# A change to a kernel

A Trainium2 kernel in raw Bass for eight cores. Each change is traced through the code before it is run; then its result is given, and at the end why.

## The inputs

From the reference program:

~~~python
kernel_name = 'mk_xattn_ffn_d2_seqx_r4_f62a4c'
~~~

The reference program's inputs, by name, type and shape, before any split over the cores:

~~~text
x: float32 [8, 256, 256]
ctx_1024: float32 [8, 256, 256]
mask_BxSxS2_bf0: bool [8, 256, 256]
L0_xattn_Wq: float32 [256, 256]
L0_xattn_bq: float32 [256]
L0_xattn_Wk: float32 [256, 256]
L0_xattn_bk: float32 [256]
L0_xattn_Wv: float32 [256, 256]
L0_xattn_bv: float32 [256]
L0_xattn_Wo: float32 [256, 256]
L0_xattn_bo: float32 [256]
L0_xattn_rel_k_table: float32 [33, 16]
L0_xattn_rel_v_table: float32 [33, 16]
L0_ffn_W_router: float32 [256, 4]
L0_ffn_W1: float32 [4, 256, 1024]
L0_ffn_b1: float32 [4, 1024]
L0_ffn_Wo: float32 [1024, 256]
L0_ffn_bo: float32 [256]
L0_ffn_ln_gamma: float32 [256]
L0_ffn_ln_beta: float32 [256]
L1_xattn_Wq: float32 [256, 256]
L1_xattn_Wk: float32 [256, 256]
L1_xattn_Wv: float32 [256, 256]
L1_xattn_Wout: float32 [256, 256]
L1_xattn_b_out: float32 [256]
L1_ffn_weight: float32 [256, 256]
~~~

## The kernel

This version passes the check below. Parts that the changes do not touch are left out, as marked.

~~~python
from contextlib import ExitStack
import numpy as np
import concourse.bass as bass
from concourse import mybir
F32 = mybir.dt.float32
BF16 = mybir.dt.bfloat16
U8 = mybir.dt.uint8
ALU = mybir.AluOpType
ACT = mybir.ActivationFunctionType
AX = mybir.AxisListType
NCORES = 8
P = 128
S, D = 256, 256
H = 16
DK = D // H
H8 = H // 2
T = S // P
C = D // P
E, I = 4, 1024
IC = I // P
R = 16
PARTS = 3
MASKED = 1.0e30
LN_EPS = 1e-5
FFN_EPS = 1e-12
BIT_EPS = 1e-8
ROUND = 1.5 * 2.0 ** 23
ROWS = 32
RG = P // ROWS
G = H // RG
STEPS = ROWS - DK
BAND = 2 * R - 1
JB = 3 * R
WIN = ROWS + JB - 1
MARGIN = R - 1
KPAD = MARGIN + S + 2 * R + 1
SCR = P * (WIN + 1)
PASSES = 4
PAIRS = H // 2
N_PAIRS = PASSES * PAIRS
S_RING, W_RING, WT_RING = 3, 3, 6
TILE = (1, 0)
KEYS = (S, S, S, P)
WARM_UP, STAY_WARM = 12, 8
SETUP_PACKS = {
# ... lines 46 to 48 left out
KEY_PACK = dict(wk0=C * D)
KEY_PAD = C * G * P
CONTEXT_PACKS = {
# ... lines 52 to 55 left out
LATE_PACK = dict(wo0=C * D, wr=C * E, wq1=C * D, wo1=C * D, wb=C * D)
LATE_FIRST = C * D + C * E
BLOCKS = S // R
CONSTS = dict(ident=P, mask_q=BLOCKS, step_k=BLOCKS + 1, step_v=T * STEPS, tail_mask=JB - BAND, parity=2, firsts=E)
def offsets(pack, at=0):
    out = {}
    for name, n in pack.items():
        out[name] = (at, n)
        at += n
    return out, at
def heads_of(n):
    layer, hp = n // (2 * PAIRS), n % PAIRS
    if layer == 0:
        g = 2 * (hp // RG)
        return (RG * g + hp % RG, RG * (g + 1) + hp % RG)
    return (2 * hp, 2 * hp + 1)
def wt_slot(n):
    return n + n // RG
ON_SCALAR = (0, 3, 4, 9, 10, 12, 15, 16, 17, 18, 21, 22, 23, 24, 25, 28, 29, 30, 31)
SLOTS_ON_SCALAR = {wt_slot(n) for n in ON_SCALAR}
def copies(slot):
    by_scalar = sum(i in SLOTS_ON_SCALAR for i in range(slot + 1))
    return slot + 1 - by_scalar, by_scalar
ORDER_TABLE = """
# ... lines 80 to 116 left out
    scores 31, probs_T 26, probs_T 27, out1 0, inverse 6, probs_T 28, probs_T 29, x3_stats 0, sums 7
    weigh 6, unload 6, quantise 0, probs_T 30, probs_T 31, inverse 7, unload 7, weigh 7, out1 1
    x3_stats 1, quantise 1, finish 0, bit 0, bit 1, finish 1
"""
ORDER = [(step, int(n)) for step, n in (entry.split() for entry in ORDER_TABLE.replace("\n", ",").split(",") if entry.strip())]
NORM_KIND = {"ffn_stats": 1, "ffn_out": 2, "l1_stats": 3, "x3_stats": 4}
NORM_ORDER = [0, 1] + [T * NORM_KIND[step] + t for step, t in ORDER if step in NORM_KIND]
def norm_count(n):
    return NORM_ORDER.index(n) + 1
def _program(nc, x, mask, consts, packs, late, rows_in, b1, w1_in, wf_in, out):
    with ExitStack() as stack:
        def sb(name, shape, dt=F32):
            return stack.enter_context(nc.sbuf_tensor(name, shape, dt))
        def sem(name):
            return stack.enter_context(nc.semaphore(name))
        def dram(name, shape):
            return nc.dram_tensor(name, shape, F32, kind="Internal").ap()
        const_mem = sb("const_mem", [P, sum(CONSTS.values())])
        const_at, _ = offsets(CONSTS)
        def const(name):
            at, n = const_at[name]
            return const_mem[:, at:at + n]
# ... lines 139 to 147 left out
        for mem, packs_there, at in ((w1_mem, SETUP_PACKS, (E - 1) * C * I), (wf_mem, CONTEXT_PACKS, 0)):
            for pack, cols in packs_there.items():
                where, end = offsets(cols, at)
                setup_at.update({n: mem[:, first:first + size] for n, (first, size) in where.items()})
                pack_at[pack] = mem[:, at:end]
                at = end
        wk0_mem = w1_mem[:, (E - 1) * C * I + C * I - KEY_PAD:]
        def setup(name):
            return setup_at[name]
        def chunks(ap, c=C):
            return ap.rearrange("p (c d) -> p c d", c=c)
# ... lines 159 to 161 left out
        late_at, _ = offsets(LATE_PACK)
        def late_w(name):
            at, n = late_at[name]
            return late_mem[:, at:at + n].rearrange("p (c d) -> p c d", c=C)
        wo0, wr, wq1, wo1, wb = [late_w(n) for n in LATE_PACK]
        b1_sb = sb("b1_sb", [P, E * I // P])
        b1_cut = sb("b1_cut", [P, PARTS, E * I // P], BF16)
        b1_parts = sb("b1_parts", [P, I], BF16)
        rows = sb("rows", [P, 5, D])
        BO0, BF_, GAMMA, BETA, BO1 = range(5)
        wb_bf = sb("wb_bf", [P, C, D], BF16)
        dv = sb("dv", [P, 3, P])
        mxv = sb("mxv", [P, G, P])
        start_mem = sb("start_mem", [P, 2 * C * S])
        rel0 = sb("rel0", [P, C, KPAD, H8])
        rel1 = sb("rel1", [P, C, KPAD, H8])
        w0 = sb("w0", [P, C, KPAD - MARGIN, H8])
        rel = [rel0, rel1]
        probs0, key0 = [w0, rel0], [0, MARGIN]
        probs1 = rel1[:, :, :, :].rearrange("p o k h -> p (o k h)")[:, 0:W_RING * 2 * S].rearrange("p (n i k) -> p n i k", n=W_RING, i=2)
        w0_flat = w0[:, :, :, :].rearrange("p o k h -> p (o k h)")
        rel1_flat = rel1[:, :, :, :].rearrange("p o k h -> p (o k h)")
        late_at1 = W_RING * 2 * S
        x_expert = [m.rearrange("p (e c s) -> p e c s", e=E, c=C) for m in (w0_flat[:, 0:E * C * P], rel1_flat[:, late_at1:late_at1 + E * C * P])]
        late_at1 += E * C * P
        band_T = [m.rearrange("p (m q) -> p m q", m=6) for m in (start_mem[:, 0:6 * P], rel1_flat[:, late_at1:late_at1 + 6 * P])]
        fn_T = [chunks(m) for m in (start_mem[:, 6 * P:8 * P], rel1_flat[:, late_at1 + 6 * P:late_at1 + 8 * P])]
        gelu_T = w0_flat[:, 1024:1024 + IC * P].rearrange("p (i s) -> p i s", i=IC)
        q1 = w0_flat[:, 2048:2048 + T * 2 * C * P].rearrange("p (t a o s) -> p t a o s", t=T, a=2, o=C)
        n2_T = chunks(w0_flat[:, 4096:4096 + C * P])
        oh_T = w0_flat[:, 4096 + C * P:4096 + (C + 1) * P].bitcast(BF16).rearrange("p (t s) -> p t s", t=T)
        k0 = sb("k0", [P, RG, G, S])
        k1 = sb("k1", [P, RG, C, S])
        v0 = sb("v0", [P, T, H, ROWS])
        v1 = sb("v1", [P, T, H, ROWS])
        q_plain, XT = chunks(start_mem[:, 0:C * S]), chunks(start_mem[:, C * S:])
        q0 = sb("q0", [P, G, S])
        band = sb("band", [P, T, C, JB, H8])
        sm = sb("sm", [P, S_RING, 2, S])
        wt = sb("wt", [P, WT_RING, T, 2, P])
        wt_flat = wt[:, :, :, :, :].rearrange("p n k i q -> p (n k i q)")
        step_bk = chunks(wt_flat[:, 0:2 * S], 2)
        mx = sb("mx", [P, PASSES, H])
        sums = sb("sums", [P, PASSES, H])
        inv = sb("inv", [P, H, DK])
        inv_T = sb("inv_T", [P, T, C, P])
        o_ext0 = sb("o_ext0", [P, G, P])
        o_T = sb("o_T", [P, C, P])
        mask_u8 = sb("mask_u8", [P, T, S], U8)
        mask_add = sb("mask_add", [P, T, S])
        def tokens(name):
            return sb(name, [P, T, D])
# ... lines 214 to 216 left out
        k1_plain = N2
        bd, mx_clip, mx_cut = Y[:, 0, :], Y[:, 1, :], X2[:, 0, 0:ROWS]
        wk0_plain = FN
        pack_at["k"] = wk0_plain[:, :, :].rearrange("p c d -> p (c d)")
        NORMS = 5 * T
# ... lines 222 to 229 left out
        PS = stack.enter_context(nc.psum_tensor("PS", [P, 8, 512], F32))
        PT, PO, SIDE_A, SIDE_B = 3, 5, 6, 7
        XT_BANK, Q_BANK, K0_BANK = (3, 7), ((4, 2), (3, 1)), (0, 4)
        K1_BANK, V1_BANK = 0, 1
        OUT = (SIDE_A, SIDE_B)
        CHAIN_A, CHAIN_B = (SIDE_A, 0), (SIDE_B, 1)
        DOWN, N2T, Q1 = ((2, 0), (SIDE_A, 0)), ((PT, 0), (SIDE_A, C * P)), ((PT + 1, 0), (SIDE_B, 0))
        def bank(n):
            return PS[:, n, :]
        def band_scores_in(o):
            return bank(5 + o)[:, 0:D].rearrange("p (r h) -> p r h", h=H8)
        def chosen_in(n):
            return bank(CHAIN_B[n])[:, 0:E * P // 2].bitcast(BF16)
        def onehot_in(n):
            return bank(CHAIN_A[n])[:, 3 * P:3 * P + P // 2].bitcast(BF16)
        def wait_copied(engine, slot):
            for signal, count in zip(wt_sbuf, copies(slot)):
                if count:
                    engine.wait_ge(signal, count)
        def copy_of(n):
            nk = KEYS[n // PAIRS] // P
            return wt[:, n % WT_RING, 0:nk, :, :], bank(PT + wt_slot(n) % 2).rearrange("p (i k q) -> p k i q", i=2, k=T)[:, 0:nk, :, :]
        def part(at, n):
            return PS[:, at[0], at[1]:at[1] + n]
        e_scr = [dram(f"e_scr{t}", (SCR * H,)) for t in range(T)]
        w_scr = [dram(f"w_scr{t}", (SCR * H,)) for t in range(T)]
        def skewed(scr, first=0, last=JB):
            return bass.AP(scr.tensor, first * H8, [[(WIN + 1) * H8, P], [SCR * H8, C], [1, (last - first) * H8]])
        def window(scr, g, first=0, halves=C):
            return bass.AP(scr.tensor, (first * SCR + ROWS * g * WIN + ROWS * g) * H8, [[WIN * H8, ROWS], [SCR * H8, halves], [1, WIN * H8]])
        x_loaded = [sem(f"x_loaded{u}") for u in range(T)]
        const_loaded = sem("const_loaded")
        late_loaded, rows_loaded = [sem(f"late_loaded{i}") for i in range(2)], [sem(f"rows_loaded{i}") for i in range(2)]
        pack_loaded = {n: sem(f"pack_{n}_loaded") for n in (*SETUP_PACKS, "k", *CONTEXT_PACKS)}
        b1_ready, b1_zeroed, b1_split, oh_zeroed = sem("b1_ready"), sem("b1_zeroed"), sem("b1_split"), sem("oh_zeroed")
        b1_loaded, mask_loaded, wf_loaded = sem("b1_loaded"), sem("mask_loaded"), sem("wf_loaded")
        w1_loaded = [sem(f"w1_loaded{half}") for half in range(2)]
        scr_zeroed, stored = [sem(f"scr_zeroed{t}") for t in range(T)], sem("stored")
        band_written = [sem(f"band_written{t}") for t in range(T)]
        rel_loaded = [sem(f"rel_loaded{t}") for t in range(T)]
        w_written = [sem(f"w_written{t}") for t in range(T)]
        band_loaded = [sem(f"band_loaded{t}") for t in range(T)]
        k0_zeroed, k1_zeroed, w0_zeroed, v1_zeroed = [sem(f"k0_zeroed{half}") for half in range(2)], sem("k1_zeroed"), sem("w0_zeroed"), sem("v1_zeroed")
        k1_spread, wk0_zeroed, wk0_padded, steps_spread, ident_cast = sem("k1_spread"), sem("wk0_zeroed"), sem("wk0_padded"), sem("steps_spread"), sem("ident_cast")
        var_ready, rs_ready = sem("var_ready"), sem("rs_ready")
        ones_made = sem("ones_made")
        zeros_made, pool_consts, steps_ready, tables_cut, pool_order, dve_order = sem("zeros_made"), sem("pool_consts"), sem("steps_ready"), sem("tables_cut"), sem("pool_order"), sem("dve_order")
        xn_ready, xT_psum, xT_sbuf = sem("xn_ready"), sem("xT_psum"), sem("xT_sbuf")
        q1_sbuf = sem("q1_sbuf")
        q_psum, q_sbuf, qr_psum, band_copied, tail_made = sem("q_psum"), sem("q_sbuf"), sem("qr_psum"), sem("band_copied"), sem("tail_made")
        step_bk_made, bd_ready, mx_ready, qx_psum, q0_ready = sem("step_bk_made"), sem("bd_ready"), sem("mx_ready"), sem("qx_psum"), sem("q0_ready")
        k0_ready = [sem(f"k0_ready{half}") for half in range(2)]
        k0_psum, v0_psum, v0_ready = sem("k0_psum"), sem("v0_psum"), sem("v0_ready")
        k1_psum, k1_ready, v1_psum, v1_ready = sem("k1_psum"), sem("k1_ready"), sem("v1_psum"), sem("v1_ready")
        wscale_ready = sem("wscale_ready")
        abs_made, wb_ready, xb_ready, mask_ready = sem("abs_made"), sem("wb_ready"), sem("xb_ready"), sem("mask_ready")
        scores_psum, scored, exped, wt_psum, weighed = [sem(n) for n in ("scores_psum", "scored", "exped", "wt_psum", "weighed")]
        wt_sbuf = [sem("wt_sbuf_by_vector"), sem("wt_sbuf_by_scalar")]
        inv_ready, unloaded = sem("inv_ready"), sem("unloaded")
# ... lines 289 to 297 left out
        def of_tile(u):
            return slice(TILE[u] * P, (TILE[u] + 1) * P)
        def tile(ap, u):
            return ap[of_tile(u), :]
        def windows(u, origin):
            for g in range(RG):
                k = TILE[u] * P + ROWS * g - origin
                yield g, slice(ROWS * g, ROWS * (g + 1)), slice(k, k + WIN)
        @block.sync
        def _(sp):
            def load_pack(n):
                sp.dma_start(pack_at[n], packs[n]).then_inc(pack_loaded[n], 16)
            sp.dma_start(X[:, 0, :], tile(x, 0)).then_inc(x_loaded[0], 16)
            sp.dma_start(const_mem[:, :], consts).then_inc(const_loaded, 16)
            for n in ("q", "c", "k"):
                load_pack(n)
            def zero_scratch(u):
                sp.dma_start(skewed(e_scr[u], JB, WIN + 1), v1[:, 0, :, :].rearrange("p h d -> p (h d)")).then_inc(scr_zeroed[u], 16)
            sp.wait_ge(v1_zeroed, 1)
            zero_scratch(0)
            zero_scratch(1)
            for n in ("w", "v", "r"):
                load_pack(n)
            sp.dma_start(b1_sb[:, :], b1.rearrange("e (c i) -> (e c) i", i=E * I // P)).then_inc(b1_loaded, 16)
            for u in range(T):
                sp.wait_ge(zeros_made, C + u)
                sp.wait_ge(scr_zeroed[u], 16)
                sp.wait_ge(band_written[u], 16)
                for g, queries, keys in list(windows(u, 0))[:RG if u else RG // 2]:
                    sp.dma_start(rel[u][queries, :, keys, :].rearrange("p o k h -> p o (k h)"), window(e_scr[u], g)).then_inc(rel_loaded[u], 16)
            for u in range(T):
                sp.dma_start(mask_u8[:, u, :], tile(mask, u)).then_inc(mask_loaded, 16)
            for step, u in ORDER:
                if step == "unload" and u < 2 * T and u % 2 == 1:
                    t = u // 2
                    sp.wait_ge(exped, PAIRS * (t + 1))
                    for g, queries, keys in windows(t, MARGIN - key0[t]):
                        sp.dma_start(window(w_scr[t], g), probs0[t][queries, :, keys, :].rearrange("p o k h -> p o (k h)")).then_inc(w_written[t], 16)
                    sp.wait_ge(w_written[t], 16 * RG)
                    sp.dma_start(band[:, t, :, :, :].rearrange("p o j h -> p o (j h)"), skewed(w_scr[t])).then_inc(band_loaded[t], 16)
                elif step == "keys1":
                    sp.wait_ge(k1_ready, 1)
                    sp.wait_ge(k1_zeroed, 1)
                    for r in range(RG):
                        own = slice(ROWS * r, ROWS * (r + 1))
                        sp.dma_start(k1[own, r, :, :], k1_plain[own, :, :]).then_inc(k1_spread, 16)
                elif step == "b1":
                    sp.wait_ge(b1_zeroed, 1)
                    for i in range(PARTS):
                        sp.wait_ge(b1_split, 2 * i + 1)
                        sp.dma_start(b1_parts[ROWS * i:ROWS * i + E, :], b1_cut[:, i, :]).then_inc(b1_ready, 16)
                elif step == "finish":
                    sp.wait_ge(out_ready, u + 1)
                    sp.dma_start(tile(out, u), N2[:, u, :]).then_inc(stored, 16)
            sp.wait_ge(stored, 16 * T)
        @block.gpsimd
        def _(pool):
            Gp = nc.gpsimd
            def deviation(n):
                pool.wait_ge(var_ready, norm_count(n))
                Gp.tensor_tensor(rs[:, n:n + 1], rs[:, n:n + 1], minus_half[:, :], ALU.pow).then_inc(rs_ready, 1)
            Gp.memset(ones[:, :], 1.0).then_inc(ones_made, 1)
            Gp.memset(minus_half[:, :], -0.5).then_inc(ones_made, 1)
            Gp.memset(wk0_mem, 0.0).then_inc(wk0_zeroed, 1)
            Gp.memset(k0[:, 2:RG, :, :], 0.0).then_inc(k0_zeroed[1], 1)
            Gp.memset(w0[:, :, S:, :], 0.0).then_inc(w0_zeroed, 1)
            pool.wait_ge(ones_made, 2)
            for u in range(T):
                deviation(u)
            pool.wait_ge(xn_ready, T)
            Gp.memset(rel0[:, 0, :, :], 0.0).then_inc(zeros_made, 1)
            pool.wait_ge(pack_loaded["k"], 16)
            pool.wait_ge(wk0_zeroed, 1)
            Gp.tensor_copy(wk0_mem.rearrange("p (n d) -> p n d", d=ROWS)[:, :, 0:DK], wk0_plain[:, :, :].rearrange("p c (h d) -> p (c h) d", d=DK)).then_inc(wk0_padded, 1)
            pool.wait_ge(const_loaded, 16)
            Gp.tensor_copy(step_mem[:, :].rearrange("p (m i) -> p m i", i=R), step_blocks.unsqueeze(2).broadcast_to([P, BLOCKS + 1, R])).then_inc(steps_spread, 1)
            Gp.tensor_copy(ident_bf[:, :], ident).then_inc(ident_cast, 1)
            Gp.memset(rel0[:, 1, :, :], 0.0).then_inc(zeros_made, 1)
            Gp.memset(rel1[:, :, :, :], 0.0).then_inc(zeros_made, 1)
            def load_expert(e, half):
                at = slice(half * I // 2, (half + 1) * I // 2)
                pool.dma_start(w1[:, e, :, at], w1_in[e][:, at].rearrange("(c p) i -> p c i", p=P)).then_inc(w1_loaded[half], 16)
            Gp.memset(k1[:, :, :, :], 0.0).then_inc(k1_zeroed, 1)
            pool.wait_ge(pack_loaded["r"], 16)
            dv_cut = setup("dv_plus").rearrange("p (j d) -> p j d", j=3)
            Gp.tensor_tensor(dv_cut, dv_cut, setup("dv_minus").unsqueeze(1).broadcast_to([P, 3, DK]), ALU.subtract).then_inc(tables_cut, 1)
            Gp.tensor_scalar(setup("mxv_minus"), setup("mxv_minus"), setup("mxv_sign"), None, ALU.mult).then_inc(tables_cut, 1)
            pool.wait_ge(tables_cut, 2)
            Gp.tensor_tensor(setup("mxv_plus"), setup("mxv_plus"), setup("mxv_minus"), ALU.add).then_inc(tables_cut, 1)
            pool.wait_ge(tables_cut, 3)
            Gp.tensor_tensor(dv[:, :, :].rearrange("p j (h d) -> p j h d", h=H8), dv_cut.unsqueeze(2).broadcast_to([P, 3, H8, DK]),
                             setup("of_head_v").unsqueeze(1).unsqueeze(3).broadcast_to([P, 3, H8, DK]), ALU.mult).then_inc(pool_consts, 1)
            Gp.tensor_tensor(mxv[:, :, :].rearrange("p g (h d) -> p g h d", h=H8), setup("mxv_plus").rearrange("p (g d) -> p g d", g=G).unsqueeze(2).broadcast_to([P, G, H8, DK]),
                             setup("of_head_x").rearrange("p (g h) -> p g h", g=G).unsqueeze(3).broadcast_to([P, G, H8, DK]), ALU.mult).then_inc(pool_consts, 1)
            pool.wait_ge(rel_loaded[0], 16 * RG)
            for e in range(E - 1):
                load_expert(e, 0)
            pool.wait_ge(k0_ready[0], RG)
            pool.wait_ge(k0_ready[1], 2 * RG)
            pool.wait_ge(q0_ready, 2)
            pool.wait_ge(pool_consts, 2)
            load_expert(E - 1, 0)
            pool.dma_start(late_mem[:, 0:LATE_FIRST], late[:, 0:LATE_FIRST]).then_inc(late_loaded[0], 16)
            pool.dma_start(rows[:, 0, :], rows_in[0:D].partition_broadcast(P)).then_inc(rows_loaded[0], 16)
            Gp.tensor_copy(v0[:, :, :, DK:ROWS], step_v.unsqueeze(2).broadcast_to([P, T, H, STEPS])).then_inc(steps_ready, 1)
            Gp.memset(b1_parts[:, :], 0.0).then_inc(b1_zeroed, 1)
            Gp.memset(oh[:, :], 0.0).then_inc(oh_zeroed, 1)
            pool.wait_ge(b1_loaded, 16)
            for i in range(PARTS):
                Gp.tensor_copy(b1_cut[:, i, :], b1_sb[:, :]).then_inc(b1_split, 1)
                if i + 1 < PARTS:
                    pool.wait_ge(b1_split, 2 * i + 1)
                    Gp.tensor_tensor(b1_sb[:, :], b1_sb[:, :], b1_cut[:, i, :], ALU.subtract).then_inc(b1_split, 1)
                    pool.wait_ge(b1_split, 2 * i + 2)
            pool.wait_ge(mask_loaded, 16 * T)
            Gp.tensor_scalar(mask_add[:, :, :], mask_u8[:, :, :], MASKED, None, ALU.mult).then_inc(pool_order, 1)
            pool.wait_ge(pool_order, 1)
            for u in range(T):
                Gp.affine_select(out=mask_add[:, u, :], in_=mask_add[:, u, :], compare_op=ALU.is_ge, fill=MASKED,
                                 base=TILE[u] * P, pattern=[[-1, S]], channel_multiplier=1).then_inc(mask_ready, 1)
            pool.wait_ge(rows_loaded[0], 16)
            pool.wait_ge(xn_ready, T)
            Gp.tensor_tensor(XB[:, :, :], X[:, :, :], rows[:, BO0:BO0 + 1, :].broadcast_to([P, T, D]), ALU.add).then_inc(xb_ready, 1)
            pool.wait_ge(band_loaded[0], 16)
            for e in range(E):
                load_expert(e, 1)
            pool.dma_start(rows[:, 1:, :].rearrange("p r d -> p (r d)"), rows_in[D:].partition_broadcast(P)).then_inc(rows_loaded[1], 16)
            def add_row(dst, src, row, t):
                return Gp.tensor_tensor(dst[:, t, :], src[:, t, :], rows[:, row, :], ALU.add)
            for step, t in ORDER:
                if step in NORM_KIND:
                    deviation(T * NORM_KIND[step] + t)
                    if step == "x3_stats":
                        n = T * NORM_KIND[step] + t
                        pool.wait_ge(rs_ready, norm_count(n))
                        Gp.tensor_scalar(rs127[:, t:t + 1], rs[:, n:n + 1], 127.0, None, ALU.mult).then_inc(rs_scaled, 1)
                elif step == "rel_v" and t == 1:
                    pool.wait_ge(band_loaded[1], 16)
                    pool.wait_ge(v0_psum, 1)
                    pool.wait_ge(k1_psum, 1)
# ... lines 438 to 446 left out
                elif step == "l1_in":
                    pool.wait_ge(n2_ready, t + 1)
                    add_row(XB2, X2, BO1, t).then_inc(xb2_ready, 1)
                elif step == "quantise" and t == 0:
                    pool.wait_ge(scale_ready, 1)
                    pool.wait_ge(rs_scaled, 1)
# ... lines 453 to 458 left out
        def _(act):
            A = nc.scalar
            def copy(dst, src):
                return A.activation(dst, src, ACT.Copy)
            act.dma_start(X[:, 1, :], tile(x, 1)).then_inc(x_loaded[1], 16)
            for u in range(T):
# ... lines 465 to 470 left out
            for t in range(T):
# ... lines 472 to 476 left out
                for o in range(C):
                    act.wait_ge(qr_psum, C * t + o + 1)
                    copy(band[:, t, o, 0:BAND, :], band_scores_in(o)[:, 0:BAND, :]).then_inc(band_copied, 1)
                if t == 1:
                    act.wait_ge(zeros_made, C)
                    act.wait_ge(scr_zeroed[0], 16)
                    act.wait_ge(band_written[0], 16)
                    for g, queries, keys in list(windows(0, 0))[RG // 2:]:
                        act.dma_start(rel[0][queries, :, keys, :].rearrange("p o k h -> p o (k h)"), window(e_scr[0], g)).then_inc(rel_loaded[0], 16)
                act.wait_ge(band_copied, C * (t + 1))
                act.wait_ge(tail_made, C * (t + 1))
                act.dma_start(skewed(e_scr[t]), band[:, t, :, :, :].rearrange("p o j h -> p o (j h)")).then_inc(band_written[t], 16)
            for half in range(2):
                act.wait_ge(k0_zeroed[half], 1)
            act.wait_ge(k0_psum, 2)
            for r in range(RG):
                own = slice(ROWS * r, ROWS * (r + 1))
                for g in range(2, G):
                    A.activation(k0[own, r, g, :], chunks(bank(K0_BANK[1]))[own, g - 2, :], ACT.Identity, bias=setup("bk")[own, g:g + 1]).then_inc(k0_ready[1], 1)
            for step, n in ORDER:
                if step == "scores":
                    a = n // PAIRS
                    act.wait_ge(scored, n + 1)
                    if n == 0:
                        act.wait_ge(w0_zeroed, 1)
                    if n - W_RING >= T * PAIRS:
                        act.wait_ge(wt_psum, wt_slot(n - W_RING) + 1)
                    for i, h in enumerate(heads_of(n)):
                        nk = KEYS[a]
                        dst = probs0[a][:, h // H8, key0[a]:key0[a] + S, h % H8] if a < T else probs1[:, n % W_RING, i, 0:nk]
                        ins = A.activation(dst, sm[:, n % S_RING, i, 0:nk], ACT.Exp, bias=mx[:, a, h:h + 1], scale=-1.0,
                                           accum_out=sums[:, a, h:h + 1])
                    ins.then_inc(exped, 1)
                elif step == "probs_T" and n in ON_SCALAR:
                    act.wait_ge(wt_psum, wt_slot(n) + 1)
                    if n >= WT_RING:
                        act.wait_ge(weighed, (n - WT_RING) // RG + 1)
                    copy(*copy_of(n)).then_inc(wt_sbuf[1], 1)
                elif step == "keys1":
                    act.wait_ge(k1_psum, 1)
                    copy(k1_plain[:, :, :], chunks(bank(K1_BANK))).then_inc(k1_ready, 1)
                elif step == "values1":
# ... lines 519 to 532 left out
                elif step == "gelu":
# ... lines 534 to 537 left out
                    A.activation(gelu_T[:, half * 4:half * 4 + 4, :], bank(SIDE_A + half).rearrange("p (i s) -> p i s", i=4), ACT.Gelu).then_inc(gelu_done, 1)
                elif step == "bit" and n == 0:
                    act.wait_ge(aT_psum, n + 1)
                    copy(chunks(a_qT[n]), bank(OUT[n])[:, 0:P].bitcast(BF16).rearrange("p (c s) -> p c s", c=C)).then_inc(aT_sbuf, 1)
# ... lines 542 to 545 left out
        def _(dve):
            V = nc.vector
            done = [0]
            def after(ins):
                done[0] += 1
                ins.then_inc(dve_order, 1)
                dve.wait_ge(dve_order, done[0])
            def norm_stats(src, n):
                after(V.bn_stats(st6[:, n, :], src))
                V.memset(gate[:, n:n + 1], 0.0)
                after(V.bn_aggr(mv[:, n, :], st6[:, n, :]))
                V.tensor_scalar(rs[:, n:n + 1], mv[:, n, 1:2], FFN_EPS if n // T == NORM_KIND["ffn_out"] else LN_EPS, None, ALU.add).then_inc(var_ready, 1)
            def normed(dst, src, n):
                dve.wait_ge(rs_ready, norm_count(n))
                return V.tensor_scalar(dst, src, mv[:, n, 0:1], rs[:, n:n + 1], ALU.subtract, ALU.mult)
            V.memset(v1[:, :, :, :], 0.0).then_inc(v1_zeroed, 1)
            V.memset(k0[:, 0:2, :, :], 0.0).then_inc(k0_zeroed[0], 1)
# ... lines 563 to 569 left out
            V.scalar_tensor_tensor(out=bd.rearrange("p (r h) -> p r h", h=H8), in0=setup("relk").unsqueeze(2).broadcast_to([P, 2 * R, H8]), scalar=setup("relk_first"),
                                   in1=of_head.unsqueeze(1).broadcast_to([P, 2 * R, H8]), op0=ALU.subtract, op1=ALU.mult).then_inc(bd_ready, 1)
            after(V.tensor_tensor(mx_cut, setup("clip_last"), setup("clip_first"), ALU.subtract))
            V.tensor_tensor(mx_clip.rearrange("p (h d) -> p h d", h=H8), mx_cut.unsqueeze(1).broadcast_to([P, H8, ROWS]),
                            of_head.unsqueeze(2).broadcast_to([P, H8, ROWS]), ALU.mult).then_inc(mx_ready, 1)
            for u in range(T):
                dve.wait_ge(q_psum, C * u + 2)
                V.tensor_scalar(q_plain[:, 1, of_tile(u)], bank(Q_BANK[u][1])[:, 0:P], setup("bq")[:, 1:2], None, ALU.add).then_inc(q1_sbuf, 1)
            def clipped(u):
                dve.wait_ge(const_loaded, 16)
                for o in range(C):
                    dve.wait_ge(band_copied, C * u + o + 1)
                    last = band_scores_in(o)[:, BAND:BAND + 1, :]
                    V.tensor_tensor(band[:, u, o, BAND:JB, :], last.broadcast_to([P, JB - BAND, H8]),
                                    tail_mask.unsqueeze(2).broadcast_to([P, JB - BAND, H8]), ALU.mult).then_inc(tail_made, 1)
            clipped(0)
            for half in range(2):
                dve.wait_ge(k0_zeroed[half], 1)
            for half in range(2):
                if half == 0:
                    dve.wait_ge(k0_psum, 1)
                    dve.wait_ge(step_bk_made, 1)
                    for r in range(RG):
                        own = slice(ROWS * r, ROWS * (r + 1))
                        V.tensor_tensor(k0[own, r, 0:2, :], chunks(bank(K0_BANK[0]))[own, :, :], step_bk[own, :, :], ALU.add).then_inc(k0_ready[0], 1)
                        if r == 1:
                            clipped(1)
                dve.wait_ge(qx_psum, half + 1)
                V.tensor_tensor(q0[:, 2 * half:2 * half + 2, :].rearrange("p g (m i) -> p g m i", i=R), bank((7, 3)[half]).rearrange("p (g m i) -> p g m i", g=2, i=R),
                                mask_q.unsqueeze(1).unsqueeze(3).broadcast_to([P, 2, BLOCKS, R]), ALU.mult).then_inc(q0_ready, 1)
            def ternary_weight():
                dve.wait_ge(wscale_ready, 1)
                after(V.reciprocal(wsum[:, 1:2], wscale[:, :]))
                after(V.tensor_scalar(wb, wb, wsum[:, 1:2], ROUND, ALU.mult, ALU.add))
                after(V.tensor_scalar(wb, wb, -ROUND, 1.0, ALU.add, ALU.min))
                V.tensor_scalar(wb_bf[:, :, :], wb, -1.0, None, ALU.max).then_inc(wb_ready, 1)
            for step, n in ORDER:
                if step == "scores":
# ... lines 608 to 615 left out
                    if n >= S_RING:
                        dve.wait_ge(exped, n - S_RING + 1)
                    V.memset(gate[:, NORMS + n:NORMS + n + 1], 0.0)
                    for i, h in enumerate(heads_of(n)):
                        added = rel[u][:, h // H8, MARGIN:MARGIN + S, h % H8] if a < T else mask_add[:, u, 0:nk]
                        ins = V.tensor_tensor_reduce(out=sm[:, n % S_RING, i, 0:nk], in0=bank(n % S_RING)[:, i * S:i * S + nk], in1=added, scale=1.0,
                                                     scalar=3.0e38, op0=ALU.add, op1=ALU.min, accum_out=mx[:, a, h:h + 1])
                    ins.then_inc(scored, 1)
                elif step == "values0":
                    dve.wait_ge(v0_psum, 1)
# ... lines 626 to 631 left out
                elif step == "sums":
                    a, own = n // 2, slice(n % 2 * H8, (n % 2 + 1) * H8)
                    dve.wait_ge(exped, RG * (n + 1))
                    after(V.reciprocal(sums[:, a, own], sums[:, a, own]))
                    if n >= 2:
                        dve.wait_ge(wt_psum, (n - 1) * (RG + 1))
                    each = sums[:, a, own].unsqueeze(2).broadcast_to([P, H8, DK])
                    if a < T:
                        V.tensor_copy(inv[:, own, :], each).then_inc(inv_ready, 1)
                    else:
                        V.scalar_tensor_tensor(out=inv[:, own, :], in0=mx[:, a, own].unsqueeze(2).broadcast_to([P, H8, DK]), scalar=0.5 * MASKED,
# ... lines 643 to 647 left out
                elif step == "unload":
                    a, half = n // 2, n % 2
                    dve.wait_ge(weighed, n + 1)
                    if a < T:
                        own = slice(TILE[a] * P // R, (TILE[a] + 1) * P // R)
                        V.tensor_tensor(o_ext[a][:, 2 * half:2 * half + 2, :].rearrange("p g (m i) -> p g m i", i=R),
                                        bank(PO)[:, 2 * half * P:(2 * half + 2) * P].rearrange("p (g m i) -> p g m i", g=2, i=R),
                                        mask_q[:, own].unsqueeze(1).unsqueeze(3).broadcast_to([P, 2, P // R, R]), ALU.mult).then_inc(unloaded, 1)
                    else:
                        wait_copied(dve, (n + 1) * (RG + 1) - 1)
# ... lines 658 to 661 left out
                elif step == "band_T":
                    dve.wait_ge(band_loaded[n], 16)
                    V.tensor_tensor(band[:, n, :, BAND:JB, :], band[:, n, :, BAND:JB, :],
                                    tail_mask.unsqueeze(1).unsqueeze(3).broadcast_to([P, C, JB - BAND, H8]), ALU.mult).then_inc(tail_masked, 1)
                elif step == "rel_v":
                    dve.wait_ge(rel_psum, n + 1)
# ... lines 668 to 754 left out
        def _(pe):
            TE = nc.tensor
            def accumulate(dst, pairs, **kw):
                for i, (lhsT, rhs) in enumerate(pairs):
                    ins = TE.matmul(dst, lhsT, rhs, start=i == 0, stop=i == len(pairs) - 1, **kw)
                return ins
            def keep_warm(free_bank, products):
                for _ in range(products):
                    TE.matmul(bank(free_bank)[:, 0:P], ones[:, :].broadcast_to([P, P]), ones[:, :].broadcast_to([P, P]), start=True, stop=True)
# ... lines 764 to 777 left out
            def band_scores(u):
                pe.wait_ge(q_sbuf, u + 1)
                pe.wait_ge(q1_sbuf, u + 1)
                if u:
                    pe.wait_ge(band_copied, C)
                    pe.wait_ge(tail_made, C)
                for o in range(C):
                    TE.matmul(bank(5 + o)[:, 0:D], q_plain[:, o, of_tile(u)], bd, start=True, stop=True).then_inc(qr_psum, 1)
# ... lines 786 to 788 left out
            def keys0(half):
                for gg in range(2):
                    g = 2 * half + gg
                    ins = accumulate(bank(K0_BANK[half])[:, gg * S:(gg + 1) * S], [(wk0[:, c, g * P:(g + 1) * P], ctxT[:, c, :]) for c in range(C)] + [(ident_bf[:, :], step_k)] * half)
                ins.then_inc(k0_psum, 1)
# ... lines 794 to 796 left out
            def extended_queries(half):
                for gg in range(2):
                    ins = TE.matmul(bank((7, 3)[half])[:, gg * S:(gg + 1) * S], mx_clip[:, gg * P:(gg + 1) * P], q_plain[:, half, :], start=True, stop=True)
                ins.then_inc(qx_psum, 1)
# ... lines 801 to 804 left out
            extended_queries(1)
            def values(dst, w):
                for kt in range(T):
                    ins = accumulate(dst[:, kt * D:(kt + 1) * D], [(ctxT[:, c, kt * P:(kt + 1) * P], w[:, c, :]) for c in range(C)])
                return ins
            for step, n in ORDER:
                if step == "scores":
                    a = n // PAIRS
                    u, nk = a % T, KEYS[a]
                    if n == 0:
                        pe.wait_ge(q0_ready, 1)
                        pe.wait_ge(k0_ready[0], RG)
                    elif n == RG:
                        pe.wait_ge(q0_ready, 2)
                        pe.wait_ge(k0_ready[1], 2 * RG)
                    elif n == T * PAIRS:
                        pe.wait_ge(k1_spread, 16 * RG)
                        pe.wait_ge(x_expert_ready, C * T)
                        pe.wait_ge(ohT_sbuf, T)
                    if n % PAIRS == 0 and a >= T:
                        pe.wait_ge(q1_ready, u + 1)
                    if n >= S_RING:
                        pe.wait_ge(scored, n - S_RING + 1)
                    for i, h in enumerate(heads_of(n)):
                        if a < T:
                            q, k = q0[:, h // RG, of_tile(u)], k0[:, h % RG, h // RG, :]
                        else:
                            q, k = q1[:, u, h % 2, h // H8, :], k1[:, h % H8 // 2, h // H8, 0:nk]
                        ins = TE.matmul(bank(n % S_RING)[:, i * S:i * S + nk], q, k, start=True, stop=True)
                    ins.then_inc(scores_psum, 1)
                elif step == "values0":
# ... lines 836 to 839 left out
                elif step == "keys1":
                    pe.wait_ge(pack_loaded["v"], 16)
                    pe.wait_ge(scored, T * PAIRS)
                    for o in range(C):
                        ins = accumulate(bank(K1_BANK)[:, o * S:(o + 1) * S], [(wk1[:, c, o * P:(o + 1) * P], ctxT[:, c, :]) for c in range(C)])
                    ins.then_inc(k1_psum, 1)
                elif step == "values1":
                    pe.wait_ge(pack_loaded["v"], 16)
                    pe.wait_ge(scored, T * PAIRS)
                    values(bank(V1_BANK), wv1).then_inc(v1_psum, 1)
                elif step == "probs_T":
                    a = n // PAIRS
                    slot = wt_slot(n)
                    pe.wait_ge(exped, n + 1)
                    if slot >= 2:
                        wait_copied(pe, slot - 2)
                    elif slot == 1:
                        pe.wait_ge(k0_ready[1], 2 * RG)
                    for i, h in enumerate(heads_of(n)):
                        for kt in range(KEYS[a] // P):
                            src = probs0[a][:, h // H8, key0[a] + kt * P:key0[a] + (kt + 1) * P, h % H8] if a < T else probs1[:, n % W_RING, i, kt * P:(kt + 1) * P]
                            ins = TE.transpose(bank(PT + slot % 2)[:, (i * T + kt) * P:(i * T + kt + 1) * P], src, ident)
                    ins.then_inc(wt_psum, 1)
                elif step == "weigh":
                    a, half = n // 2, n % 2
                    wait_copied(pe, wt_slot(RG * n + RG - 1))
                    if n == 0:
                        pe.wait_ge(v0_ready, 1)
                        pe.wait_ge(steps_ready, 1)
                    else:
                        pe.wait_ge(unloaded, n)
                    nk = KEYS[a] // P
                    for i in range(2):
                        for kt in range(nk):
                            for r in range(RG):
                                pair = RG * n + r
                                h = heads_of(pair)[i]
                                g = h // RG if a < T else half
                                v = (v0 if a < T else v1)[:, kt, h, :]
                                first, last = kt == 0 and (a < T or i == 0), kt == nk - 1 and (a < T or i == 1)
                                ins = TE.matmul(bank(PO)[ROWS * r:ROWS * (r + 1), g * P:(g + 1) * P], v, wt[:, pair % WT_RING, kt, i, :],
                                                start=first, stop=last, skip_group_check=True)
                    ins.then_inc(weighed, 1)
                elif step == "inverse":
# ... lines 884 to 887 left out
                elif step == "band_T":
# ... lines 889 to 892 left out
                    for m in range(6):
                        o, j = m // 3, m % 3
                        dst = bank(CHAIN_A[n])[:, m * P:(m + 1) * P] if m < 4 else bank(CHAIN_B[n])[:, (m - 4) * P:(m - 3) * P]
                        ins = TE.transpose(dst, band[:, n, o, R * j:R * (j + 1), :].rearrange("p j h -> p (j h)"), ident)
                    ins.then_inc(bandT_psum, 1)
                elif step == "rel_v":
# ... lines 899 to 935 left out
                elif step == "down":
                    pe.wait_ge(wf_loaded, 16)
                    if n == 0:
                        pe.wait_ge(scored, T * PAIRS)
                    pe.wait_ge(gelu_done, n + 1)
                    for i in range(n % 2 * IC // 2, (n % 2 + 1) * IC // 2):
# ... lines 942 to 960 left out
                elif step == "out1":
# ... lines 962 to 966 left out
                    if n == 1:
                        pe.wait_ge(scored, N_PAIRS)
                        keep_warm(2, STAY_WARM)
                elif step == "bit":
# ... lines 971 to 978 left out
def image(a):
    return np.ascontiguousarray(a.reshape(-1, P, a.shape[1]).transpose(1, 0, 2).reshape(P, -1))
# ... lines 981 to 993 left out
def kernel(**inputs):
# ... lines 995 to 999 left out
    def zeros(*shape):
        return np.zeros(shape, np.float32)
# ... lines 1002 to 1037 left out
    for core in range(NCORES):
        own = {"x": np.ascontiguousarray(w["x"][core]), "mask": np.ascontiguousarray(w["mask_BxSxS2_bf0"][core])}
# ... lines 1040 to 1044 left out
    def given(n):
        a = maps[0][f"in_{n}"]
        return nc.dram_tensor(f"in_{n}", a.shape, mybir.dt.from_np(a.dtype), kind="ExternalInput").ap()
    result = nc.dram_tensor("out", (S, D), F32, kind="ExternalOutput").ap()
# ... lines 1049 to 1053 left out
~~~

## The check

Each version is built for the chip and then run in the instruction-level simulator with its race detector on. The run must end, and the outputs must be finite and agree with the reference within bounds. A version can fail by a data race, a semaphore race, a deadlock, NaN or inf, wrong values, a read of memory that it has not written, or a refusal by the build. The simulator fills memory that was never written with NaN and refuses most reads of bytes that still belong to an earlier tile.

## Change 1, to the kernel above

~~~diff
--- before.py
+++ after.py
@@ -175,11 +175,11 @@
         start_mem = sb("start_mem", [P, 2 * C * S])
         rel0 = sb("rel0", [P, C, KPAD, H8])
         rel1 = sb("rel1", [P, C, KPAD, H8])
-        w0 = sb("w0", [P, C, KPAD - MARGIN, H8])
+        w0 = sb("w0", [P, C, H8, KPAD - MARGIN])
         rel = [rel0, rel1]
-        probs0, key0 = [w0, rel0], [0, MARGIN]
+        probs0, key0 = [w0, rel0[:, :, :, :].rearrange("p o k h -> p (o k h)").rearrange("p (o h k) -> p o h k", o=C, h=H8)], [0, MARGIN]
         probs1 = rel1[:, :, :, :].rearrange("p o k h -> p (o k h)")[:, 0:W_RING * 2 * S].rearrange("p (n i k) -> p n i k", n=W_RING, i=2)
-        w0_flat = w0[:, :, :, :].rearrange("p o k h -> p (o k h)")
+        w0_flat = w0[:, :, :, :].rearrange("p o h k -> p (o h k)")
         rel1_flat = rel1[:, :, :, :].rearrange("p o k h -> p (o k h)")
         late_at1 = W_RING * 2 * S
         x_expert = [m.rearrange("p (e c s) -> p e c s", e=E, c=C) for m in (w0_flat[:, 0:E * C * P], rel1_flat[:, late_at1:late_at1 + E * C * P])]
@@ -197,6 +197,10 @@
         q_plain, XT = chunks(start_mem[:, 0:C * S]), chunks(start_mem[:, C * S:])
         q0 = sb("q0", [P, G, S])
         band = sb("band", [P, T, C, JB, H8])
+        CUT = (RG - 1) * ROWS + WIN
+        k1_flat, band_flat = k1[:, :, :, :].rearrange("p r c s -> p (r c s)"), band[:, :, :, :, :].rearrange("p t o j h -> p (t o j h)")
+        cut = [[m.rearrange("p (k h) -> p k h", h=H8) for m in (first[:, 0:CUT * H8], second)] for first, second in (
+            (k1_flat, band_flat[:, 0:CUT * H8]), (rel1_flat, rel1_flat[:, CUT * H8:2 * CUT * H8]))]
         sm = sb("sm", [P, S_RING, 2, S])
         wt = sb("wt", [P, WT_RING, T, 2, P])
         wt_flat = wt[:, :, :, :, :].rearrange("p n k i q -> p (n k i q)")
@@ -267,6 +271,7 @@
         scr_zeroed, stored = [sem(f"scr_zeroed{t}") for t in range(T)], sem("stored")
         band_written = [sem(f"band_written{t}") for t in range(T)]
         rel_loaded = [sem(f"rel_loaded{t}") for t in range(T)]
+        cut_made, margin_zeroed = [sem(f"cut_made{t}") for t in range(T)], sem("margin_zeroed")
         w_written = [sem(f"w_written{t}") for t in range(T)]
         band_loaded = [sem(f"band_loaded{t}") for t in range(T)]
         k0_zeroed, k1_zeroed, w0_zeroed, v1_zeroed = [sem(f"k0_zeroed{half}") for half in range(2)], sem("k1_zeroed"), sem("w0_zeroed"), sem("v1_zeroed")
@@ -328,12 +333,14 @@
             for u in range(T):
                 sp.dma_start(mask_u8[:, u, :], tile(mask, u)).then_inc(mask_loaded, 16)
             for step, u in ORDER:
-                if step == "unload" and u < 2 * T and u % 2 == 1:
-                    t = u // 2
-                    sp.wait_ge(exped, PAIRS * (t + 1))
-                    for g, queries, keys in windows(t, MARGIN - key0[t]):
-                        sp.dma_start(window(w_scr[t], g), probs0[t][queries, :, keys, :].rearrange("p o k h -> p o (k h)")).then_inc(w_written[t], 16)
-                    sp.wait_ge(w_written[t], 16 * RG)
+                if step == "unload" and u < 2 * T:
+                    t, o = u // 2, u % 2
+                    sp.wait_ge(cut_made[t], o + 1)
+                    for g in range(RG):
+                        sp.dma_start(window(w_scr[t], g, o, 1), cut[t][o][ROWS * g:ROWS * (g + 1), ROWS * g:ROWS * g + WIN, :].rearrange("p k h -> p (k h)").unsqueeze(1)).then_inc(w_written[t], 16)
+                    if o == 0:
+                        continue
+                    sp.wait_ge(w_written[t], 16 * RG * C)
                     sp.dma_start(band[:, t, :, :, :].rearrange("p o j h -> p o (j h)"), skewed(w_scr[t])).then_inc(band_loaded[t], 16)
                 elif step == "keys1":
                     sp.wait_ge(k1_ready, 1)
@@ -360,7 +367,7 @@
             Gp.memset(minus_half[:, :], -0.5).then_inc(ones_made, 1)
             Gp.memset(wk0_mem, 0.0).then_inc(wk0_zeroed, 1)
             Gp.memset(k0[:, 2:RG, :, :], 0.0).then_inc(k0_zeroed[1], 1)
-            Gp.memset(w0[:, :, S:, :], 0.0).then_inc(w0_zeroed, 1)
+            Gp.memset(w0[:, :, :, S:], 0.0).then_inc(w0_zeroed, 1)
             pool.wait_ge(ones_made, 2)
             for u in range(T):
                 deviation(u)
@@ -377,7 +384,6 @@
             def load_expert(e, half):
                 at = slice(half * I // 2, (half + 1) * I // 2)
                 pool.dma_start(w1[:, e, :, at], w1_in[e][:, at].rearrange("(c p) i -> p c i", p=P)).then_inc(w1_loaded[half], 16)
-            Gp.memset(k1[:, :, :, :], 0.0).then_inc(k1_zeroed, 1)
             pool.wait_ge(pack_loaded["r"], 16)
             dv_cut = setup("dv_plus").rearrange("p (j d) -> p j d", j=3)
             Gp.tensor_tensor(dv_cut, dv_cut, setup("dv_minus").unsqueeze(1).broadcast_to([P, 3, DK]), ALU.subtract).then_inc(tables_cut, 1)
@@ -400,6 +406,15 @@
             pool.dma_start(late_mem[:, 0:LATE_FIRST], late[:, 0:LATE_FIRST]).then_inc(late_loaded[0], 16)
             pool.dma_start(rows[:, 0, :], rows_in[0:D].partition_broadcast(P)).then_inc(rows_loaded[0], 16)
             Gp.tensor_copy(v0[:, :, :, DK:ROWS], step_v.unsqueeze(2).broadcast_to([P, T, H, STEPS])).then_inc(steps_ready, 1)
+            def cut_band(t, o):
+                k = TILE[t] * P - MARGIN + key0[t]
+                pool.wait_ge(exped, PAIRS * t + RG * (o + 1))
+                Gp.tensor_copy(cut[t][o], probs0[t][:, o, :, k:k + CUT].rearrange("p h k -> p k h")).then_inc(cut_made[t], 1)
+            pool.wait_ge(w0_zeroed, 1)
+            pool.wait_ge(band_written[0], 16)
+            pool.wait_ge(band_written[1], 16)
+            cut_band(0, 0)
+            cut_band(0, 1)
             Gp.memset(b1_parts[:, :], 0.0).then_inc(b1_zeroed, 1)
             Gp.memset(oh[:, :], 0.0).then_inc(oh_zeroed, 1)
             pool.wait_ge(b1_loaded, 16)
@@ -418,6 +433,14 @@
             pool.wait_ge(rows_loaded[0], 16)
             pool.wait_ge(xn_ready, T)
             Gp.tensor_tensor(XB[:, :, :], X[:, :, :], rows[:, BO0:BO0 + 1, :].broadcast_to([P, T, D]), ALU.add).then_inc(xb_ready, 1)
+            pool.wait_ge(scored, PAIRS)
+            Gp.memset(probs0[1][:, :, :, 0:MARGIN], 0.0).then_inc(margin_zeroed, 1)
+            pool.wait_ge(w_written[0], 16 * RG * C)
+            Gp.memset(k1[:, :, :, :], 0.0).then_inc(k1_zeroed, 1)
+            pool.wait_ge(margin_zeroed, 1)
+            pool.wait_ge(scored, T * PAIRS)
+            cut_band(1, 0)
+            cut_band(1, 1)
             pool.wait_ge(band_loaded[0], 16)
             for e in range(E):
                 load_expert(e, 1)
@@ -503,7 +526,7 @@
                         act.wait_ge(wt_psum, wt_slot(n - W_RING) + 1)
                     for i, h in enumerate(heads_of(n)):
                         nk = KEYS[a]
-                        dst = probs0[a][:, h // H8, key0[a]:key0[a] + S, h % H8] if a < T else probs1[:, n % W_RING, i, 0:nk]
+                        dst = probs0[a][:, h // H8, h % H8, key0[a]:key0[a] + S] if a < T else probs1[:, n % W_RING, i, 0:nk]
                         ins = A.activation(dst, sm[:, n % S_RING, i, 0:nk], ACT.Exp, bias=mx[:, a, h:h + 1], scale=-1.0,
                                            accum_out=sums[:, a, h:h + 1])
                     ins.then_inc(exped, 1)
@@ -857,7 +880,7 @@
                         pe.wait_ge(k0_ready[1], 2 * RG)
                     for i, h in enumerate(heads_of(n)):
                         for kt in range(KEYS[a] // P):
-                            src = probs0[a][:, h // H8, key0[a] + kt * P:key0[a] + (kt + 1) * P, h % H8] if a < T else probs1[:, n % W_RING, i, kt * P:(kt + 1) * P]
+                            src = probs0[a][:, h // H8, h % H8, key0[a] + kt * P:key0[a] + (kt + 1) * P] if a < T else probs1[:, n % W_RING, i, kt * P:(kt + 1) * P]
                             ins = TE.transpose(bank(PT + slot % 2)[:, (i * T + kt) * P:(i * T + kt + 1) * P], src, ident)
                     ins.then_inc(wt_psum, 1)
                 elif step == "weigh":
~~~

### Trace

1. The hunks, in order.
 - `w0` becomes `[P, C, H8, 289]`. `probs0[1]` becomes a `(o h k)` view of `rel0` with k = 304. `w0_flat` follows the new order.
 - `CUT`, `k1_flat`, `band_flat` and `cut[t][o]` are added as aliases in `k1`, `band` and `rel1`.
 - Semaphores `cut_made[0..1]` and `margin_zeroed` are added.
 - SP at `unload` 0..3 stores one half of `w_scr[t]` from `cut`. The `w_written` target becomes 16·RG·C.
 - Pool: the `w0` tail memset is re-indexed; the `k1` memset moves later; `cut_band` runs four times; a margin memset of `rel0` is added.
 - ACT exp and PE transpose address `probs0` with h before k.

2. Sizes. WIN = 32+48-1 = 79, CUT = 96+79 = 175, and CUT·H8 = 1400 elements. `k1` has 4·2·256 = 2048 per partition, `band` has 2·2·48·8 = 1536, and `rel1` has 2·304·8 = 4864, needing 2800. All fit. `w0` stays at 2·8·289 = 4624, and its highest visible alias, `oh_T`, ends at 4096+256+128 = 4480. No SBUF tensor is added.

3. Does `cut_band` read the right keys?
 - For t = 0, TILE = 1 and key0 = 0, so k = 128-15 = 113 and the slice is 113..287. Exp fills 0..255, and `Gp.memset(w0[:, :, :, S:], 0.0)` fills 256..288.
 - For t = 1, TILE = 0 and key0 = 15, so k = 0 and the slice is 0..174. The margin memset fills 0..14; exp fills 15..270. The stale tail 271..303, which holds old `rel0` data under a different index order, is never reached.
 - The origins equal the old `windows(t, MARGIN - key0[t])`.

4. Are all heads of half o written by then? `heads_of(0..3)` gives heads 0-3 and 4-7; pairs 4..7 give 8-15. `PAIRS * t + RG * (o + 1)` is 4, 8, 12, 16, which matches. Pool also waits for `w0_zeroed` and `margin_zeroed`. Closed by those waits.

5. The copy is a Pool `tensor_copy`, SBUF to SBUF in F32, with partition in dim 0 and source `p k h` steps 1 and 289 (t = 0) or 304 (t = 1). It is a legal operand. Each partition is read and written by its own core, and a strided inner read only costs time.

6. The store. For group g, source rows 32g..32g+31 and keys 32g..32g+78 give `[32, 1, 632]`. `window(w_scr[t], g, o, 1)` has shape `[32][1][632]`, offset by o·SCR·H8. Row r of group g starts at 80·32g+79r, and `skewed` reads at 80·(32g+r), so it reads positions r..r+47, at most 78. The last group ends at key 96+79 = 175. Values and bounds agree.

7. Counts. Each t issues 2·4 DMAs of 16, so `w_written[t]` ends at 128. Both waits (SP before the `band` load, Pool before the `k1` memset for t = 0) ask for 128, the full total, so partial completions cannot satisfy them. `cut_made[t]` is incremented twice by the Pool queue, which the Trainium skill describes as strict FIFO per core with completion over all eight cores; the first wait, at 1, precedes half 0's store.

8. `cut[0][1]` lies in `band` 0..1399, covering band[0] and part of band[1]. Prior users are the ACT copies, DVE tails and the two stores to `e_scr`. Pool waits for both `band_written[t]`, and each of those stores follows `band_copied` and `tail_made`. Next writer: the `skewed(w_scr[0])` load, after `w_written[0]` reaches 128, so the cut has been read. The load into band[1] comes later on SP and also after that wait. Closed.

9. `cut[0][0]` lies in `k1`. Its memset now follows `w_written[0]` = 128, and the spread DMAs wait for `k1_zeroed`. No earlier printed access to `k1` remains. Closed.

10. `cut[1]` lies in `rel1` 0..2799. DVE reads `rel1` as the added term for pairs 8..15; `pool.wait_ge(scored, T * PAIRS)` closes that. Does exp 16 overwrite it too early? `probs1` slot 1 is elements 512..1023, inside `cut[1][0]`, and ACT waits only for `scored` 17. PE's scores 16 waits for `x_expert_ready` = 4, which by its use covers tile 1's expert input. That input follows tile 1's relative values, `band_T` 1, `band_loaded[1]` and therefore `w_written[1]` = 128. The middle links are partly left out, but `band_T` visibly starts with `band_loaded[n]`. `x_expert[1]` and `band_T[1]`, overlapping `cut[1][1]`, sit behind the same load.

11. The margin memset against its neighbours. It overwrites old `rel0` bytes after `scored` = 8, the last DVE read for tile 0. It may run beside exp 8..15 in the same tensor, but those write k 15..270 of each head and the memset writes 0..14. PE reads begin at 15. Bytes are disjoint. Exp 8 itself waits for `scored` 9, so it cannot overtake the reads either.

12. `w0` reuse by `x_expert[0]`, `gelu_T` and `q1`: does Pool's cut finish first? These hold tile-0 results needing `band_loaded[0]`, behind `w_written[0]` and `cut_made[0]`. Ordered as far as the printed lines show.

13. Can the longer waits deadlock?
 - Pool's first cuts need exped 8, while `steps_ready`, needed by weigh 0, is issued ahead of them. `pool_consts` and `q0_ready` are also earlier.
 - An SP `b1` step needs `b1_split`, which Pool reaches after exped 8 with no SP step of the loop required.
 - The `k1` memset needs SP's unload 1; an SP `keys1` ahead of unload 1 would form a cycle.
 - Pool's own ORDER loop, with the deviations, now starts after exped 16 instead of after `band_loaded[0]`. A DVE or PE step before scores 15 that needs `rs_ready` for `ffn_stats` 0 would form a cycle too.

14. The deciding ORDER lines are left out. What is printed: `keys1` on PE waits for `scored` = 16, so it stands after scores 15. Unload 1 belongs to pairs 4..7. Tile 0's norm stands behind two DMA round trips after unload 1, and the Trainium skill puts each at about 2 µs fixed. An order placing `keys1` before unload 1, or a tile-0 norm consumer before scores 15, is not shown. The suspicion remains open but without support.

15. Other changed uses: exp and transpose both index `h // H8, h % H8, k`, consistent with the writers. ACT still waits for `w0_zeroed` at n = 0. Three more semaphores are added; the total cannot be formed, but the visible list is below the 256 on the core, of which some are reserved.

16. Weighing. No data fault appears in the printed code. The riskiest new access is `cut[1]` over `probs1`, closed by `pe.wait_ge(x_expert_ready, C * T)` through the `band` load. The residual risk is a cycle through the unseen ORDER at Pool's wait for exped 16, then an unseen user of the aliased bytes. The forecast is a pass.

Verdict before the run: it passes the check (chance of passing: 75 in 100).

### Result

The version passed the check.

## Why change 1 passed

A near version failed with a data race:

~~~text
RaceCondition: Serialization hazard (Pool instruction with Q7 core 2 reading SBUF partitions 32-47 then Pool instruction with Q7 core 0 reading SBUF partitions 32-47): the earlier instruction is Pool instruction #30 and engine Pool is only synchronized with Pool instructions through #23 when the current instruction issues; two Q7 cores both reading, or both writing, the same 16 SBUF partitions at the same time can corrupt data and hang the Pool engine (seen on trn2 hardware). Make the Pool engine wait for the earlier instruction's completion before it issues the current one.
Earlier instruction:
[cut]
~~~

From that version to this one (the hunks that bear on the fault; 2 others are left out):

~~~diff
--- before.py
+++ after.py
@@ -193,5 +193,4 @@
         k0 = sb("k0", [P, RG, G, S])
         k1 = sb("k1", [P, RG, C, S])
-        cut = k1[:, :, :, :].rearrange("p r c s -> p (r c s)")[:, 0:C * WIN * H8].rearrange("p (o k h) -> p o k h", o=C, h=H8)
         v0 = sb("v0", [P, T, H, ROWS])
         v1 = sb("v1", [P, T, H, ROWS])
@@ -199,4 +198,8 @@
         q0 = sb("q0", [P, G, S])
         band = sb("band", [P, T, C, JB, H8])
+        CUT = (RG - 1) * ROWS + WIN
+        k1_flat, band_flat = k1[:, :, :, :].rearrange("p r c s -> p (r c s)"), band[:, :, :, :, :].rearrange("p t o j h -> p (t o j h)")
+        cut = [[m.rearrange("p (k h) -> p k h", h=H8) for m in (first[:, 0:CUT * H8], second)] for first, second in (
+            (k1_flat, band_flat[:, 0:CUT * H8]), (rel1_flat, rel1_flat[:, CUT * H8:2 * CUT * H8]))]
         sm = sb("sm", [P, S_RING, 2, S])
         wt = sb("wt", [P, WT_RING, T, 2, P])
@@ -331,10 +334,12 @@
                 sp.dma_start(mask_u8[:, u, :], tile(mask, u)).then_inc(mask_loaded, 16)
             for step, u in ORDER:
-                if step == "unload" and u < 2 * T and u % 2 == 1:
-                    t = u // 2
-                    for g, queries, _ in windows(t, MARGIN - key0[t]):
-                        sp.wait_ge(cut_made[t], RG + g + 1)
-                        sp.dma_start(window(w_scr[t], g), cut[queries, :, :, :].rearrange("p o k h -> p o (k h)")).then_inc(w_written[t], 16)
-                    sp.wait_ge(w_written[t], 16 * RG)
+                if step == "unload" and u < 2 * T:
+                    t, o = u // 2, u % 2
+                    sp.wait_ge(cut_made[t], o + 1)
+                    for g in range(RG):
+                        sp.dma_start(window(w_scr[t], g, o, 1), cut[t][o][ROWS * g:ROWS * (g + 1), ROWS * g:ROWS * g + WIN, :].rearrange("p k h -> p (k h)").unsqueeze(1)).then_inc(w_written[t], 16)
+                    if o == 0:
+                        continue
+                    sp.wait_ge(w_written[t], 16 * RG * C)
                     sp.dma_start(band[:, t, :, :, :].rearrange("p o j h -> p o (j h)"), skewed(w_scr[t])).then_inc(band_loaded[t], 16)
                 elif step == "keys1":
@@ -403,9 +408,10 @@
             Gp.tensor_copy(v0[:, :, :, DK:ROWS], step_v.unsqueeze(2).broadcast_to([P, T, H, STEPS])).then_inc(steps_ready, 1)
             def cut_band(t, o):
+                k = TILE[t] * P - MARGIN + key0[t]
                 pool.wait_ge(exped, PAIRS * t + RG * (o + 1))
-                for g in range(RG):
-                    own, k = slice(ROWS * g, ROWS * (g + 1)), TILE[t] * P + ROWS * g - MARGIN + key0[t]
-                    Gp.tensor_copy(cut[own, o, :, :], probs0[t][own, o, :, k:k + WIN].rearrange("p h k -> p k h")).then_inc(cut_made[t], 1)
+                Gp.tensor_copy(cut[t][o], probs0[t][:, o, :, k:k + CUT].rearrange("p h k -> p k h")).then_inc(cut_made[t], 1)
             pool.wait_ge(w0_zeroed, 1)
+            pool.wait_ge(band_written[0], 16)
+            pool.wait_ge(band_written[1], 16)
             cut_band(0, 0)
             cut_band(0, 1)
~~~

The weak point is the Pool copy in `cut_band`. The near version issued one copy per `own = slice(ROWS * g, ROWS * (g + 1))`.

The settled rule is that Q7 cores are counted from an operand's start partition. With g = 1 the operand starts at partition 32, so core 0 reads 32-47. A full-width instruction starting at 0 has core 2 reading those same partitions. The message reports exactly this pair of cores and supplies the hazard: two cores both reading, or both writing, the same 16 partitions with no completion wait between them.

The message cuts off the instructions. The earlier one is likely the full-width copy of `step_v` into `v0`, issued shortly before `cut_band(0, 0)`. The g = 0 copy uses only cores 0 and 1, so it cannot be the one named.

The passing version issues `Gp.tensor_copy(cut[t][o], probs0[t][:, o, :, k:k + CUT]...)` on all 128 partitions from 0. Core 2 then keeps 32-47, in step with the full-width Pool neighbours. The shift by group moves to the store, `ROWS * g:ROWS * g + WIN`, which is why each row keeps `CUT` = 175 keys instead of 79. The simulator pass does not settle chip behaviour.

The trace in hindsight. The forecast was right. Step 5 decided it: "each partition is read and written by its own core" holds because the copy starts at partition 0. It did not compare the neighbouring Pool instructions or say that a start at 32 would change the mapping, and step 16 ranked the `rel1` overlap as riskier.

Step 13 is false in "starts after exped 16 instead of after `band_loaded[0]`": `pool.wait_ge(band_loaded[0], 16)` still stands after `cut_band(1, 1)`, so both waits apply.

Steps 10, 12, 13 and 14 rested partly on left-out lines. The pass settles, in the simulator, the doubts about a cycle through ORDER and about reuse of the aliased bytes.

To carry over. When Pool work is split into partition groups, map each operand's Q7 cores from its start partition and compare them with the Pool instructions not yet known complete. A full-width copy from partition 0 stays aligned with full-width neighbours, and the per-group offset can move into the DMA.
